# A change to a kernel

A Trainium2 kernel in raw Bass for eight cores. Each change is traced through the code before it is run; then its result is given, and at the end why.

## The inputs

From the reference program:

~~~python
kernel_name = 'mk_prb_d1_jaxref_2048_850e49'
def setup_inputs(seed: int = 0):
    np.random.seed(seed)
    _w = jnp.asarray
    def _L0_attn_setup():
        import jax, jax.numpy as jnp
        import numpy as np
        EMBED_DIM = 2048
        NUM_HEADS = 16
        HEAD_DIM = EMBED_DIM // NUM_HEADS
        KV_C = 512
        Q_C = 1536
        B, S = (2, 2048)
        SCALE = 1.0 / np.sqrt(HEAD_DIM)
        key = jax.random.key(seed)
        ks = jax.random.split(key, 6)
        init = lambda k, shape: jax.random.normal(k, shape, dtype=jnp.float32) / np.sqrt(shape[1])
        return {'x': jax.random.normal(ks[0], (B, S, EMBED_DIM), dtype=jnp.float32), 'w_dq': init(ks[1], (Q_C, EMBED_DIM)), 'w_uq': init(ks[2], (NUM_HEADS * HEAD_DIM, Q_C)), 'w_dkv': init(ks[3], (KV_C, EMBED_DIM)), 'w_ukv': init(ks[4], (2 * NUM_HEADS * HEAD_DIM, KV_C)), 'w_out': init(ks[5], (EMBED_DIM, EMBED_DIM))}
    _L0_attn_in = _L0_attn_setup()
    def _L0_ffn_setup():
        import jax, jax.numpy as jnp
        import numpy as np
        EPS = 1e-05
        def _weight_quant(w):
            scale = jnp.clip(jnp.mean(jnp.abs(w)), EPS, None)
            wq = jnp.clip(jnp.round(w / scale), -1.0, 1.0) * scale
            return w + jax.lax.stop_gradient(wq - w)
        def _act_quant(x):
            scale = 127.0 / jnp.clip(jnp.max(jnp.abs(x), axis=-1, keepdims=True), EPS, None)
            xq = jnp.clip(jnp.round(x * scale), -128.0, 127.0) / scale
            return x + jax.lax.stop_gradient(xq - x)
        def _bitlinear(x, w):
            return jnp.einsum('...i,oi->...o', _act_quant(x), _weight_quant(w))
        key = jax.random.key(seed)
        k1, k2, k3, k4 = jax.random.split(key, 4)
        d_model, d_ffn = (2048, 8192)
        B, S = (4, 2048)
        x = jax.random.normal(k1, (B, S, d_model), dtype=jnp.float32)
        w_gate = jax.random.normal(k2, (d_ffn, d_model), dtype=jnp.float32) * d_model ** (-0.5)
        w_up = jax.random.normal(k3, (d_ffn, d_model), dtype=jnp.float32) * d_model ** (-0.5)
        w_down = jax.random.normal(k4, (d_model, d_ffn), dtype=jnp.float32) * d_ffn ** (-0.5)
        return {'x': x, 'w_gate': w_gate, 'w_up': w_up, 'w_down': w_down}
    _L0_ffn_in = _L0_ffn_setup()
    _d = {
        "L0_attn_x": _L0_attn_in["x"],
        "L0_attn_w_dq": _L0_attn_in["w_dq"],
        "L0_attn_w_uq": _L0_attn_in["w_uq"],
        "L0_attn_w_dkv": _L0_attn_in["w_dkv"],
        "L0_attn_w_ukv": _L0_attn_in["w_ukv"],
        "L0_attn_w_out": _L0_attn_in["w_out"],
        "L0_ffn_w_gate": _L0_ffn_in["w_gate"],
        "L0_ffn_w_up": _L0_ffn_in["w_up"],
        "L0_ffn_w_down": _L0_ffn_in["w_down"],
    }
    _x0 = _d["L0_attn_x"]
    _d["L0_attn_x"] = jax.random.normal(jax.random.fold_in(jax.random.key(seed), 1), (2, 4096, 2048), dtype=_x0.dtype)
    del _x0
    return _d
~~~

## The kernel

This version passes the check below. Parts that the changes do not touch are left out, as marked.

~~~python
import math
import contextlib
import numpy as np
import ml_dtypes
import concourse.bass as bass
import concourse.mybir as mybir
from concourse.bass_utils import run_bass_kernel_spmd
F32 = mybir.dt.float32
BF16 = mybir.dt.bfloat16
F16 = mybir.dt.float16
I32 = mybir.dt.int32
I16 = mybir.dt.int16
AF = mybir.ActivationFunctionType
ALU = mybir.AluOpType
AX = mybir.AxisListType.X
NCORES = 8
D = 2048
FD = 16
QCD = 12
KVCD = 4
HN = 16
FF = 8192
FH = FF // 128
NK = 4608
NKC = 36
NQ = 1024
NQT = 8
SCALE = 1.0 / math.sqrt(128.0)
F16B = 1536.0
EPS = 1e-5
# ... lines 31 to 34 left out
NW = float(D) * FF
TILES = [0, 4, 1, 5, 2, 6, 3, 7] + list(range(8, NKC))
def items_of(h):
    fl = [f for j in range(9) for f in (("k", h + 1, j), ("v", h + 1, j))] if h + 1 < HN else []
    return fl[:3] + [("o", h - 1, 0)] + fl[3:] if h >= 1 else fl
FIRST_ITEMS = [f for j in range(9) for f in (("k", 0, j), ("v", 0, j))]
ALL_ITEMS = FIRST_ITEMS + [f for h in range(HN) for f in items_of(h)] + [("o", HN - 1, 0)]
# ... lines 42 to 48 stand in the diff
V_AFTER = (1, 2, 4, 5, 7, 8, 10, 11, 13, 14, 16, 17)
S_AFTER = (3, 9, 15, 22, 29)
XR = 6
H_SLOT = [(p + 2) % 4 if p < 22 else p % 2 for p in range(FH // 2 - 2)]
H_USE = [1 + H_SLOT[:p].count(s) for p, s in enumerate(H_SLOT)]
H_PREV = [max([q for q in range(p) if H_SLOT[q] == s], default=None) for p, s in enumerate(H_SLOT)]
def h_place(n):
    return (n + 4) % FH
def build_nc():
# ... lines 58 to 61 left out
    wdkv_d = nc.dram_tensor("wdkvt", [KVCD, 128, D], F32, kind="ExternalInput").ap()
    wukv_d = nc.dram_tensor("wukvT", [512, 2 * D], F32, kind="ExternalInput").ap()
    wo_d = nc.dram_tensor("wot", [FD, 128, D], F32, kind="ExternalInput").ap()
    wg_d = nc.dram_tensor("wgt", [FH, 128, D], F32, kind="ExternalInput").ap()
    wu_d = nc.dram_tensor("wut", [FH, 128, D], F32, kind="ExternalInput").ap()
    wd_d = nc.dram_tensor("wdt", [FH, 128, D], F32, kind="ExternalInput").ap()
    xot_d = nc.dram_tensor("xot", [FD, 128, NQ], F32, kind="ExternalInput").ap()
    masks_d = nc.dram_tensor("masks", [128, 128], BF16, kind="ExternalInput").ap()
    ident_d = nc.dram_tensor("identc", [128, 128], BF16, kind="ExternalInput").ap()
    cid_d = nc.dram_tensor("cidc", [1, 8], I32, kind="ExternalInput").ap()
# ... lines 72 to 78 stand in the diff
    masksb = at("masksb", [128, 128], BF16, 206)
    qcur = at("qcur", [128, 2, NQ], BF16, 0.5)
    small = {}
    off = 4.5 * KB
    for name, shape, dt in (
            ("mv", [128, NKC, 2], F32), ("lnv", [128, NKC], F32), ("rstd", [128, NKC], F32),
            ("nbias", [128, NKC], F32), ("bst", [128, 2, 4, 6], F32), ("scq", [128, 8], F32),
            ("xnmax", [128, 8], F32), ("acc3", [128, 4], F32), ("thr", [128, 16], F32),
            ("sgs", [128, 8], F32),
            ("hlow", [128, 8], F32), ("vec", [128, 4, 8], F32), ("identf", [128, 128], F32), ("auxs", [128, 16], F32),
# ... lines 89 to 94 left out
    scq, xnmax, acc3, thr = small["scq"], small["xnmax"], small["acc3"], small["thr"]
    sgs, hlow = small["sgs"], small["hlow"]
    vec, identf, auxs, cpool = small["vec"], small["identf"], small["auxs"], small["cpool"]
    onesf, cids, rcp = small["onesf"], small["cids"], small["rcp"]
# ... lines 99 to 103 left out
    otall = at("otall", [128, HN, NQ], BF16, 76)
    xrs = tuple(at("xr%d" % i, [128, D], F32, kb) for i, kb in enumerate((44, 52, 60, 68, 152, 196)))
    xnf = at("xnf", [128, 2, FD, 512], BF16, 76)
    xnofm = at("xnofm", [128, FD, NQ], BF16, 108)
    xntb = at("xntb", [128, 3, D], BF16, 140)
    qcfm = at("qcfm", [128, QCD, NQ], BF16, 140)
    wdkv = at("wdkv", [128, KVCD, FD, 128], BF16, 164)
    wring = at("wring", [128, 4, D], BF16, 180)
    xo = at("xo", [128, 2, D], F32, 60)
    sfa, sfb = at("sfa", [128, D], F32, 180), at("sfb", [128, D], F32, 188)
# ... lines 114 to 141 stand in the diff
    qrow = at("qrow", [128, NQ], F32, 136)
    hqs = (at("hqa", [128, 34, NQ], BF16, 8), at("hqb", [128, 16, NQ], BF16, 76), at("hqc", [128, 14, NQ], BF16, 108))
    hqi = (at("hqai", [128, 34, NQ], I16, 8), at("hqbi", [128, 16, NQ], I16, 76), at("hqci", [128, 14, NQ], I16, 108))
    dgd = at("dgd", [128, 8, 128], F32, 128)
    aob = at("aob", [128, 2, NQ], BF16, 132)
    td1 = at("td1", [128, 2, 4, 4, 128], BF16, 158)
    td1i = at("td1i", [128, 2, D], I16, 158)
    dst = at("dst", [128, 2, D], F32, 166)
# ... lines 150 to 153 left out
    accTw = at("accTw", [128, 3, 128], F32, 206.25)
    pp = tuple(nc.alloc_psum_tensor("pp%d" % i, [128, 1024], F32) for i in range(4))
    banks = tuple(pp[i // 2][:, 512 * (i % 2):512 * (i % 2) + 512] for i in range(8))
# ... lines 157 to 159 left out
    def sem(name):
        return stack.enter_context(nc.semaphore(name))
# ... lines 162 to 166 left out
    tp_mm, tp_v, dkv_mm, dkv_s = sem("tp_mm"), sem("tp_v"), sem("dkv_mm"), sem("dkv_s")
    xo_ld, xqn_s, xqm_v, xq_sc, xqr_s, xq_v = ((sem("xo_ld0"), sem("xo_ld1")), sem("xqn_s"), sem("xqm_v"),
                                               sem("xq_sc"), sem("xqr_s"), sem("xq_v"))
    xt_mm, xt_v, xqs_o = sem("xt_mm"), sem("xt_v"), (sem("xqs_o0"), sem("xqs_o1"))
    qp_mm, qp_ev = sem("qp_mm"), sem("qp_ev")
    f_in, p_f = (sem("f_in0"), sem("f_in1")), sem("p_f")
    p_in, p_u = tuple(sem("p_in%d" % i) for i in range(4)), sem("p_u")
    v_in, p_v = tuple(sem("v_in%d" % i) for i in range(V_RING)), sem("p_v")
    s_in, p_s = tuple(sem("s_in%d" % i) for i in range(S_RING)), sem("p_s")
    pg_in, p_g, sd_v, sd_t = (sem("pg_in0"), sem("pg_in1")), sem("p_g"), sem("sd_v"), sem("sd_t")
    kv_mm, kv_ev = sem("kv_mm"), sem("kv_ev")
    sc_mm, ex_s, pv_mm = sem("sc_mm"), sem("ex_s"), sem("pv_mm")
    rc_v, nr_v, vo_v, t0_v, qw_v, qc_v = sem("rc_v"), sem("nr_v"), sem("vo_v"), sem("t0_v"), sem("qw_v"), sem("qc_v")
    op_mm, ao_v, ao_o = sem("op_mm"), sem("ao_v"), (sem("ao_o0"), sem("ao_o1"))
    wo_in = tuple(sem("wo_in%d" % i) for i in range(6))
    xqf_in, sc_v, sc_t, sg_v, sg_mm, sg_row = (sem("xqf_in"), sem("sc_v"), sem("sc_t"), sem("sg_v"),
# ... lines 183 to 190 stand in the diff
    hq_v, hq_s = sem("hq_v"), sem("hq_s")
    d_in, dt_s, dq_v = (sem("d_in0"), sem("d_in1")), sem("dt_s"), sem("dq_v")
    d1_mm, d2_mm, ym_v, yx_v, y_v = sem("d1_mm"), sem("d2_mm"), sem("ym_v"), sem("yx_v"), sem("y_v")
    xo_in, ao_in = (sem("xo_in0"), sem("xo_in1")), (sem("ao_in0"), sem("ao_in1"))
    y_o, y_l = tuple(sem("y_o%d" % i) for i in range(4)), sem("y_l")
    scale_blocks = [w[k] for w in (wg_d, wu_d, wd_d) for k in range(FH)]
    def acc_col(k, half=0):
        return accTw[:, k // 64, 2 * (k % 64) + half:2 * (k % 64) + half + 1]
    def heads_out(bank_no):
        return pp[bank_no // 2].ap()[:, 512 * (bank_no % 2):512 * (bank_no % 2) + 387].rearrange(
            "p (b c) -> p b c", c=129)
    sums_out = (heads_out(0), heads_out(2)[:, 0:2, :], heads_out(1))
    onrm_out = (onrm[:, 0:3, :], onrm.ap().rearrange("p (a b) c -> p a b c", b=4)[:, :, 3, :], onrm[:, 4:7, :])
    def hq(n):
# ... lines 205 to 210 stand in the diff
        return hqi[part][:, n - first, :]
    def sync_prog(e):
        e.dma_start(out=identb[:], in_=ident_d).then_inc(c_id, 16)
        for it in range(XR):
# ... lines 215 to 226 left out
        for k in range(NU):
            e.wait_ge(qp_mm, 2 * (QCD + 2 * k))
            if k >= 4:
                e.wait_ge(p_u, k - 3)
            e.dma_start(out=sring[:, k % 4, :], in_=scale_blocks[NF + k]).then_inc(p_in[k % 4], 16)
        e.wait_ge(p_u, NU)
        for b in range(NV):
# ... lines 234 to 244 stand in the diff
            elif n >= 4:
                e.wait_ge(gt_s, n - 3)
            e.dma_start(out=gst[:, n % 2, :], in_=wg_d[n]).then_inc(gw_in[n % 2], 16)
            if n in (2, 3):
                e.wait_ge(t0_v, 2 * n - 2)
            elif n >= 4:
                e.wait_ge(ut_s, n - 3)
            e.dma_start(out=ust[:, n % 2, :], in_=wu_d[n]).then_inc(uw_in[n % 2], 16)
        def load_h(p):
            if p == 0:
                e.wait_ge(hs_o[0], 16 * 15)
                e.wait_ge(hs_o[1], 16 * 15)
# ... lines 257 to 263 stand in the diff
                e.wait_ge(hq_v, 2 * H_PREV[p] + 6)
            e.dma_start(out=hpair[H_SLOT[p]].ap().rearrange("p a c -> p (a c)"), in_=hs_d[p]
# ... lines 266 to 272 stand in the diff
        for p in range(9):
            load_h(p)
        load_wd(0)
# ... lines 276 to 282 left out
        def load_y(oc):
            if oc == 0:
                e.wait_ge(d1_mm, 16)
                e.wait_ge(hq_v, FH)
# ... lines 287 to 300 left out
        for oc in range(4, FD):
# ... lines 302 to 309 left out
    def pool_prog(e):
# ... lines 311 to 321 left out
        for n in range(4, QCD + FD):
# ... lines 323 to 332 left out
            if n in (5, 8, 14, 17):
                cc = (5, 8, 14, 17).index(n)
                if cc == 2:
                    e.wait_ge(xqn_s, NQT)
                e.dma_start(out=wukv[:, cc, :], in_=wukv_d[cc * 128:(cc + 1) * 128, :]).then_inc(wu_c, 16)
        e.wait_ge(qp_mm, 2 * (QCD + FD))
        for b in range(NS):
            if b >= S_RING:
# ... lines 341 to 363 stand in the diff
            if oc + 6 < FD:
                e.dma_start(out=wob[:, oc % 6, :, :].rearrange("p f c -> p (f c)"), in_=wo_d[oc + 6]
                            ).then_inc(wo_in[oc % 6], 16)
        for oc in range(FD - 1):
            e.wait_ge(y_v, oc + 1)
            e.dma_start(out=y_d[oc * 128:(oc + 1) * 128, :], in_=hst[:, oc % 4, :]).then_inc(y_o[oc % 4], 16)
        e.wait_ge(y_v, FD)
        e.dma_start(out=y_d[128 * (FD - 1):128 * FD, 0:512], in_=hst[:, 3, 0:512]).then_inc(y_o[3], 16)
# ... lines 372 to 374 left out
    def act_prog(e):
        def dkv_evac(d):
            gi, cc = divmod(d, KVCD)
            e.wait_ge(dkv_mm, d + 1)
            e.activation(out=ckv[:, cc, gi * 512:(gi + 1) * 512], in_=banks[cc], func=AF.Identity).then_inc(dkv_s, 1)
        def abs_full(k, buf, ready, n, done):
            e.wait_ge(ready, n)
            e.activation(out=buf, in_=buf, func=AF.Abs, accum_out=acc_col(k)).then_inc(done, 1)
# ... lines 383 to 417 left out
        def abs_half(i):
# ... lines 419 to 421 left out
            e.activation(out=buf, in_=buf, func=AF.Abs, accum_out=acc_col(S_FIRST + b, half)).then_inc(p_s, 1)
        pk = 0
        for h in range(HN):
            for t in range(NKC):
# ... lines 426 to 430 left out
                e.activation(out=ptile[:, n % 4, q0:512], in_=banks[3 + n % 3][:, q0:512], func=AF.Exp, scale=SCALE,
                             bias=EXPB).then_inc(ex_s, 1)
                if t in S_AFTER and pk < 2 * NS:
                    abs_half(pk)
# ... lines 435 to 457 stand in the diff
            e.activation(out=hq(n), in_=hqint(n), func=AF.Identity).then_inc(hq_s, 1)
        def tern_wd(m, out):
            e.wait_ge(d_in[m % 2], 16 * (m // 2 + 1))
            e.wait_ge(sd_v, 4)
            e.activation(out=out, in_=dst[:, m % 2, :], func=AF.Identity, scale=thr[:, 2:3]).then_inc(dt_s, 1)
# ... lines 463 to 478 left out
    def dve_prog(e):
# ... lines 480 to 551 left out
        def abs_half(i):
            b, half = divmod(i, 2)
            e.wait_ge(v_in[b % V_RING], 16 * (b // V_RING + 1))
            e.reduce_sum(out=acc_col(V_FIRST + b, half), in_=svr[:, b % V_RING, 1024 * half:1024 * half + 1024],
                         axis=AX, apply_absolute_value=True).then_inc(p_v, 1)
# ... lines 557 to 581 left out
        def normalise(h):
            e.wait_ge(pv_mm, NKC * (h + 1))
            if h >= 1:
                e.wait_ge(kv_mm, ITEM_NO["o", h - 1, 0])
                e.wait_ge(nr_v, 3 * h)
# ... lines 587 to 589 left out
            for g in range(3):
                e.wait_ge(rc_v, 3 * h + g + 1)
                e.tensor_tensor(out=onrm_out[g], in0=sums_out[g][:, :, 0:128],
                                in1=cols[g].unsqueeze(2).to_broadcast([128, 2 if g == 1 else 3, 128]), op=ALU.mult
                                ).then_inc(nr_v, 1)
        def tern_first(n, gu):
            e.wait_ge((gw_in, uw_in)[gu][n], 16)
            e.tensor_scalar(out=twi[:, n, gu, :], in0=(gst, ust)[gu][:, n, :], scalar1=thr[:, gu:gu + 1],
                            scalar2=None, op0=ALU.mult).then_inc(t0_v, 1)
# ... lines 599 to 604 stand in the diff
            e.wait_ge(p_v, 2 * NV)
            e.wait_ge(p_s, 2 * NS)
            for mi in range(2):
                e.reduce_sum(out=acc3[:, mi:mi + 1], in_=accTw[:, mi, :], axis=AX).then_inc(sc_v, 1)
            e.wait_ge(sc_t, 1)
            e.tensor_copy(out=auxs[0:1, 4:6], in_=banks[7][0:1, 0:2]).then_inc(sc_v, 1)
        def weight_rows():
            e.wait_ge(sc_t, 2)
            e.tensor_scalar(out=auxs[:, 8:10], in0=banks[7][:, 0:2], scalar1=1.0 / NW, scalar2=EPS,
                            op0=ALU.mult, op1=ALU.max).then_inc(sc_v, 1)
            e.wait_ge(sc_v, 4)
            e.reciprocal(out=thr[:, 0:2], in_=auxs[:, 8:10]).then_inc(sc_v, 1)
# ... lines 617 to 641 left out
        for h in range(HN):
            if h >= 1:
                normalise(h - 1)
            for i, f in enumerate(items_of(h)):
                item_evac(f, 6 + ITEM_NO[f] % 2)
                if i == 4:
                    q_copy(h + 1)
                if i in V_AFTER and pk < 2 * NV:
                    abs_half(pk)
# ... lines 651 to 700 stand in the diff
            if s >= 4:
                e.wait_ge(hb_in[H_SLOT[p]], 16 * H_USE[p])
            src = hst[:, s, :] if s < 4 else hpair[H_SLOT[p]][:, half, :]
            if s == 34:
                e.wait_ge(op_mm, 2 * FD)
# ... lines 706 to 708 left out
            e.tensor_tensor(out=hqint(n), in0=src, in1=qrow[:], op=ALU.mult).then_inc(hq_v, 1)
        def clip_wd(m, out, src):
            e.wait_ge(dt_s, m + 1)
            e.tensor_scalar(out=out, in0=src, scalar1=-1.0, scalar2=1.0, op0=ALU.max, op1=ALU.min).then_inc(dq_v, 1)
        def clip1(b):
            clip_wd(b, td1[:, b % 2, :, :, :].rearrange("p f o c -> p (f o c)"), td1i[:, b % 2, :])
# ... lines 715 to 726 stand in the diff
        e.tensor_scalar(out=vec[:, 1, :], in0=vec[:, 0, :], scalar1=1.0 / 127.0, scalar2=None, op0=ALU.mult
# ... lines 728 to 734 stand in the diff
        e.scalar_tensor_tensor(out=thr[:, 7:8], in0=auxs[:, 10:11], scalar=1.0 / (127.0 * 127.0),
                               in1=auxs[:, 9:10], op0=ALU.mult, op1=ALU.mult).then_inc(sd_v, 1)
        e.wait_ge(sd_v, 5)
        e.wait_ge(hx_v, 4)
        e.reciprocal(out=vec[:, 2, :], in_=vec[:, 1, :]).then_inc(hx_v, 1)
        e.tensor_scalar(out=vec[:, 3, :], in0=vec[:, 3, :], scalar1=thr[:, 7:8], scalar2=None, op0=ALU.mult
                        ).then_inc(hx_v, 1)
        e.wait_ge(hx_v, 6)
        for t in range(8):
            e.tensor_scalar(out=dgh[:, t, :], in0=identf[:], scalar1=vec[:, 2, t:t + 1], scalar2=None,
                            op0=ALU.mult).then_inc(dg_v, 1)
# ... lines 746 to 755 stand in the diff
                ao_evac(oc)
            if oc == 0:
                for s in range(4):
# ... lines 759 to 798 left out
        for oc in range(4):
# ... lines 800 to 812 left out
        for oc in range(4, FD):
# ... lines 814 to 821 left out
    def pe_prog(e):
        e.wait_ge(c_id, 16)
        for i in range(NKC + 4):
            if i < NKC:
                e.wait_ge(xn_s, i + 1)
                for half in range(2):
                    if i >= 2:
                        e.wait_ge(tp_v, 2 * (i - 2) + half + 1)
                    for f in range(8):
                        fc = 8 * half + f
                        mm = e.transpose(out=tbanks[2 * (i % 2) + half][:, f * 128:(f + 1) * 128],
                                         in_=xntb[:, i % 3, fc * 128:(fc + 1) * 128], identity=identb[:])
                    mm.then_inc(tp_mm, 1)
            if i >= 4:
# ... lines 836 to 840 left out
                for fc in range(FD):
# ... lines 842 to 844 left out
                    mm = e.matmul(out=banks[cc], lhsT=wdkv[:, cc, fc, :], rhs=rhs,
# ... lines 846 to 848 left out
        def own_transpose(it):
            e.wait_ge(xq_v, it + 1)
            for half in range(2):
                if it >= 2:
                    e.wait_ge(xt_v, 2 * (it - 2) + half + 1)
                for f in range(8):
                    fc = 8 * half + f
                    mm = e.transpose(out=tbanks[2 * (it % 2) + half][:, f * 128:(f + 1) * 128],
# ... lines 857 to 859 left out
        for n in range(QCD + FD):
# ... lines 861 to 864 left out
            for half in range(2):
# ... lines 866 to 869 left out
                for fc in range(nch):
                    mm = e.matmul(out=banks[i % 4], lhsT=wring[:, n % 4, fc * 128:(fc + 1) * 128],
# ... lines 872 to 888 left out
        def fill_mm(f, bank_no, lo, hi):
            kind, i, j = f
            if kind == "o":
                if lo == 0:
                    e.wait_ge(nr_v, 3 * (i + 1))
                out = obank if bank_no == 3 else tbanks[bank_no - 4]
                for u in range(2 * lo, 2 * hi):
                    mm = e.transpose(out=out[:, 128 * u:128 * u + 128], in_=onrm[:, u, :], identity=identb[:])
            else:
                bank = banks[bank_no]
                for u in range(lo, hi):
                    if kind == "k":
                        mm = e.matmul(out=bank, lhsT=wukv[:, u, i * 128:(i + 1) * 128],
                                      rhs=ckv[:, u, j * 512:(j + 1) * 512], start=(u == 0), stop=(u == 3))
                    else:
                        for cc in range(KVCD):
                            mm = e.matmul(out=bank[:, 128 * u:128 * u + 128],
                                          lhsT=ckv[:, cc, (4 * j + u) * 128:(4 * j + u + 1) * 128],
                                          rhs=wukv[:, cc, D + i * 128:D + (i + 1) * 128],
                                          start=(cc == 0), stop=(cc == 3))
            if hi == 4:
                mm.then_inc(kv_mm, 1)
# ... lines 911 to 948 left out
        def weigh(n):
# ... lines 950 to 958 left out
            for b in range(key % 4 if key < 8 else 0, 4):
                mm = e.matmul(out=out_block(key, b), lhsT=ptile[:, n % 4, 128 * b:128 * b + 128],
# ... lines 961 to 984 left out
        for h in range(HN):
            items = items_of(h)
            for t in range(NKC):
# ... lines 988 to 995 left out
                for i, lo, hi in todo:
                    f = items[i]
                    if lo == 0:
                        e.wait_ge(kv_ev, ITEM_NO[f] - 2)
                    fill_mm(f, 6 + ITEM_NO[f] % 2, lo, hi)
# ... lines 1001 to 1054 stand in the diff
        for b in range(16):
            e.wait_ge(dq_v, b + 1)
            for hc in range(4 * b, 4 * b + 4):
                e.wait_ge(hq_s, h_place(hc) + 1)
                for o in range(4):
                    for half in range(2):
                        mm = e.matmul(out=banks[2 * o + half], lhsT=td1[:, b % 2, hc % 4, o, :],
                                      rhs=hq(hc)[:, half * 512:(half + 1) * 512], start=(hc == 0), stop=(hc == FH - 1))
            mm.then_inc(d1_mm, 1)
        for oc in range(4, FD - 1):
            e.wait_ge(ym_v, oc - 3)
            for q in range(4):
                m = 16 + 4 * (oc - 4) + q
                e.wait_ge(dq_v, m + 1)
                for hc in range(16 * q, 16 * q + 16):
                    for half in range(2):
                        mm = e.matmul(out=banks[2 * (oc % 4) + half], lhsT=td2[:, (m - 16) % 6, hc % 16, :],
# ... lines 1072 to 1074 left out
        for half in range(2):
            for hc in range(FH):
# ... lines 1077 to 1079 left out
                mm = e.matmul(out=banks[6 + half], lhsT=td2[:, (m - 16) % 6, hc % 16, :],
# ... lines 1081 to 1128 left out
        (b0, i0), (b1, i1) = halves_of(c)
# ... lines 1130 to 1142 left out
        (b0, i0), (b1, i1) = halves_of(c)
# ... lines 1144 to 1146 left out
~~~

## The check

Each version is built for the chip and then run in the instruction-level simulator with its race detector on. The run must end, and the outputs must be finite and agree with the reference within bounds. A version can fail by a data race, a semaphore race, a deadlock, NaN or inf, wrong values, a read of memory that it has not written, or a refusal by the build. The simulator fills memory that was never written with NaN and refuses most reads of bytes that still belong to an earlier tile.

## Change 1, to the kernel above

~~~diff
--- before.py
+++ after.py
@@ -42,7 +42,7 @@
 ITEM_NO = {f: i + 1 for i, f in enumerate(ALL_ITEMS)}
 NITEM = len(ALL_ITEMS)
 LAST_FILL = ITEM_NO["v", HN - 1, 8]
-NF, NU, NV, NS = 4, 8, 83, 35
+NF, NU, NV, NS = 4, 8, 87, 35
 NG = 3 * FH - NF - NU - NV - NS
 V_FIRST, S_FIRST, G_FIRST = NF + NU, NF + NU + NV, NF + NU + NV + NS
 V_RING, S_RING = 4, 2
@@ -72,7 +72,7 @@
     y_d = nc.dram_tensor("y", [D, NQ], F32, kind="ExternalOutput").ap()
     hs_d = nc.dram_tensor("hs", [FH // 2, 128, 2 * NQ], F32).ap()
     aos_d = nc.dram_tensor("aos", [FD, 128, NQ], BF16).ap()
-    xqs_d = nc.dram_tensor("xqs", [NQT, 128, D], BF16).ap()
+    xqs_d = nc.dram_tensor("xqs", [NQT, 128, D], F16).ap()
     def at(name, shape, dt, kb):
         return nc.alloc_sbuf_tensor_at(name, shape, dt, offset=SB0 + int(kb * KB))
     identb = at("identb", [128, 128], BF16, 0)
@@ -114,28 +114,32 @@
     xnq = at("xnq", [128, D], F32, 92)
     xqi = at("xqi", [128, D], I16, 100)
     xqt = at("xqt", [128, D], BF16, 104)
-    xqf = at("xqf", [128, 2, FD, 128], BF16, 196)
+    xqf = at("xqf", [128, 2, FD, 128], F16, 196)
     sring = at("sring", [128, 4, D], F32, 108)
     svr = at("svr", [128, V_RING, D], F32, 108)
     ssr = at("ssr", [128, S_RING, D], F32, 158)
-    sgb = at("sgb", [128, 2, D], F32, 124)
+    sgb = at("sgb", [128, 2, D], F32, 182)
     kg = at("kg", [128, 2, NK], BF16, 140)
     vg = at("vg", [128, 2, NKC, 130], BF16, 175.5)
     ptile = at("ptile", [128, 4, 512], BF16, 194)
     onrm = at("onrm", [128, 8, 128], BF16, 198)
     qdyn = at("qdyn", [128, 2, 3, 512], BF16, 200)
-    xqfm = at("xqfm", [128, NQT, FD, 128], BF16, 8)
+    xqfm = at("xqfm", [128, NQT, FD, 128], F16, 108)
+    tsum = at("tsum", [128, 3, 4, 8, 128], F16, 8)
     gst = at("gst", [128, 2, D], F32, 40)
     ust = at("ust", [128, 2, D], F32, 56)
     sgrow = at("sgrow", [128, NQ], F32, 72)
-    gs = at("gs", [128, 2, NQ], F32, 108)
-    hmx = at("hmx", [128, NQ], F32, 116)
-    hmn = at("hmn", [128, NQ], F32, 120)
+    gs = at("gs", [128, 2, NQ], F32, 198)
+    hmx = at("hmx", [128, NQ], F32, 32)
+    p1s = at("p1s", [128, 2, 512], F32, 36)
+    p7s = at("p7s", [128, 512], F32, 0.5)
+    qsn = at("qsn", [128, 512], F32, 156)
     dgh = at("dgh", [128, 8, 128], F32, 124)
-    dga = at("dga", [128, 8, 128], F32, 108)
+    dga = at("dga", [128, 8, 128], F32, 32)
     wob = at("wob", [128, 6, FD, 128], BF16, 182)
-    tw = at("tw", [128, 3, 2, FD, 128], BF16, 158)
-    twi = at("twi", [128, 3, 2, FD * 128], I16, 158)
+    tw = at("tw", [128, 2, 2, FD, 128], F16, 158)
+    twi = at("twi", [128, 2, 2, FD * 128], I16, 158)
+    ws = at("ws", [128, 4, 8, 128], F16, 174)
     hst = at("hst", [128, 4, NQ], F32, 140)
     hpair = tuple(at("hpair%d" % i, [128, 2, NQ], F32, kb) for i, kb in enumerate((140, 148, 108, 116)))
     drow = at("drow", [128, NQ], F32, 0.5)
@@ -183,8 +187,11 @@
                                                sem("sg_mm"), sem("sg_row"))
     gw_in, uw_in = (sem("gw_in0"), sem("gw_in1")), (sem("uw_in0"), sem("uw_in1"))
     gt_s, ut_s, tg_v, tu_v = sem("gt_s"), sem("ut_s"), sem("tg_v"), sem("tu_v")
-    g_mm, u_mm, gs_v, si_s, h_v, hm_v = (sem("g_mm"), sem("u_mm"), sem("gs_v"), sem("si_s"),
-                                         sem("h_v"), sem("hm_v"))
+    m1, m2, m3, m4, m5, m6, m7 = tuple(sem("m%d" % i) for i in range(1, 8))
+    ws1_v, ws2_v, ws3_v, ws4_v, ts_v = sem("ws1_v"), sem("ws2_v"), sem("ws3_v"), sem("ws4_v"), sem("ts_v")
+    s1_s, s7_s, sq_s, c11_v, c21_v, c22_v = (sem("s1_s"), sem("s7_s"), sem("sq_s"), sem("c11_v"),
+                                             sem("c21_v"), sem("c22_v"))
+    gs_v, si_s, h_v, ha_s, hm_v = sem("gs_v"), sem("si_s"), sem("h_v"), sem("ha_s"), sem("hm_v")
     hs_o = (sem("hs_o0"), sem("hs_o1"))
     hb_in = tuple(sem("hb_in%d" % i) for i in range(4))
     hx_t, hx_v, dg_v, row_mm, row_v = sem("hx_t"), sem("hx_v"), sem("dg_v"), sem("row_mm"), sem("row_v")
@@ -205,6 +212,12 @@
         n = h_place(n)
         part, first = (0, 0) if n < 34 else (1, 34) if n < 50 else (2, 50)
         return hqs[part][:, n - first, :]
+    def gate_w(n, k):
+        return tw[:, n % 2, 0, 8 * k:8 * k + 8, :]
+    def up_w(n, k):
+        return tw[:, n % 2, 1, 8 * k:8 * k + 8, :]
+    def own(half, k):
+        return xqfm[:, 4 * half:4 * half + 4, 8 * k:8 * k + 8, :]
     def hqint(n):
         n = h_place(n)
         part, first = (0, 0) if n < 34 else (1, 34) if n < 50 else (2, 50)
@@ -234,11 +247,12 @@
             if b >= V_RING:
                 e.wait_ge(p_v, 2 * (b - V_RING + 1))
             e.dma_start(out=svr[:, b % V_RING, :], in_=scale_blocks[V_FIRST + b]).then_inc(v_in[b % V_RING], 16)
-        e.wait_ge(kv_ev, LAST_FILL)
+        e.wait_ge(p_v, 2 * NV)
         e.wait_ge(xqs_o[0], 64)
         e.wait_ge(xqs_o[1], 64)
         e.dma_start(out=xqfm.ap().rearrange("p t f c -> p t (f c)"), in_=xqs_d.rearrange("t p c -> p t c")
                     ).then_inc(xqf_in, 16)
+        e.wait_ge(kv_ev, LAST_FILL)
         for n in range(FH):
             if n in (2, 3):
                 e.wait_ge(t0_v, 2 * n - 3)
@@ -257,7 +271,7 @@
                 e.wait_ge(h_v, FH)
             elif p == 1:
                 e.wait_ge(hx_t, 1)
-                e.wait_ge(hm_v, 2 * FH + 1)
+                e.wait_ge(hm_v, FH)
             elif p in (2, 3):
                 e.wait_ge(hq_v, 2 * (p - 1))
             else:
@@ -266,7 +280,7 @@
                         ).then_inc(hb_in[H_SLOT[p]], 16)
         def load_wd(m):
             if m == 0:
-                e.wait_ge(u_mm, FH)
+                e.wait_ge(m3, FH)
             if m >= 2:
                 e.wait_ge(dt_s, m - 1)
             e.dma_start(out=dst[:, m % 2, :], in_=wd_d[m]).then_inc(d_in[m % 2], 16)
@@ -341,23 +355,23 @@
                 e.wait_ge(p_s, 2 * (b - S_RING + 1))
             e.dma_start(out=ssr[:, b % S_RING, :], in_=scale_blocks[S_FIRST + b]).then_inc(s_in[b % S_RING], 16)
         e.wait_ge(pv_mm, NKC * HN)
-        for oc in range(6):
-            if oc == 4:
-                e.wait_ge(kv_mm, NITEM)
-            e.dma_start(out=wob[:, oc, :, :].rearrange("p f c -> p (f c)"), in_=wo_d[oc]).then_inc(wo_in[oc], 16)
-        e.wait_ge(p_v, 2 * NV)
-        e.wait_ge(p_s, 2 * NS)
         for j in range(2):
             e.dma_start(out=sgb[:, j, :], in_=scale_blocks[G_FIRST + j]).then_inc(pg_in[j], 16)
-        for n in range(FH):
-            e.wait_ge(h_v, n + 1)
-            if n % 2 == 1 and n < FH - 4:
-                s = n // 2 % 2
-                e.dma_start(out=hs_d[n // 2], in_=hst[:, 2 * s:2 * s + 2, :].rearrange("p a c -> p (a c)")
+        for n in range(1, FH + 1):
+            if n + 1 < NG:
+                e.wait_ge(p_g, n)
+                e.dma_start(out=sgb[:, (n + 1) % 2, :], in_=scale_blocks[G_FIRST + n + 1]).then_inc(pg_in[(n + 1) % 2], 16)
+            if n == NG + 2:
+                e.wait_ge(p_g, NG)
+                for oc in range(4):
+                    e.dma_start(out=wob[:, oc, :, :].rearrange("p f c -> p (f c)"), in_=wo_d[oc]).then_inc(wo_in[oc], 16)
+            e.wait_ge(h_v, n)
+            if n % 2 == 0 and n <= FH - 4:
+                s = (n // 2 - 1) % 2
+                e.dma_start(out=hs_d[n // 2 - 1], in_=hst[:, 2 * s:2 * s + 2, :].rearrange("p a c -> p (a c)")
                             ).then_inc(hs_o[s], 16)
-            if 4 <= n < NG + 2:
-                e.wait_ge(p_g, n - 3)
-                e.dma_start(out=sgb[:, n % 2, :], in_=scale_blocks[G_FIRST + n - 2]).then_inc(pg_in[n % 2], 16)
+        for oc in range(4, 6):
+            e.dma_start(out=wob[:, oc, :, :].rearrange("p f c -> p (f c)"), in_=wo_d[oc]).then_inc(wo_in[oc], 16)
         for oc in range(FD):
             e.wait_ge(ao_v, oc + 1)
             e.dma_start(out=aos_d[oc], in_=aob[:, oc % 2, :]).then_inc(ao_o[oc % 2], 16)
@@ -435,23 +449,46 @@
                     pk += 1
         assert pk == 2 * NS
         e.wait_ge(pv_mm, NKC * HN)
-        for st in range(FH + 4):
-            if 2 <= st < FH:
-                if st >= 3:
-                    e.wait_ge(u_mm, st - 2)
-                e.wait_ge(gw_in[st % 2], 16 * (st // 2 + 1))
-                e.activation(out=twi[:, st % 3, 0, :], in_=gst[:, st % 2, :], func=AF.Identity, scale=thr[:, 0:1]
+        def h_abs(n):
+            e.wait_ge(h_v, n + 1)
+            e.activation(out=gs[:, n % 2, :], in_=hst[:, n % 4, :], func=AF.Abs).then_inc(ha_s, 1)
+        for st in range(FH + 1):
+            if st >= 2:
+                h_abs(st - 2)
+            if st < FH:
+                e.wait_ge(m1, st + 1)
+                if st >= 2:
+                    e.wait_ge(c11_v, st - 1)
+                e.activation(out=p1s[:, st % 2, :], in_=banks[6 + st % 2], func=AF.Identity).then_inc(s1_s, 1)
+                e.wait_ge(m7, st + 1)
+                if st >= 1:
+                    e.wait_ge(c22_v, st)
+                e.activation(out=p7s[:], in_=banks[4 + st % 2], func=AF.Identity).then_inc(s7_s, 1)
+            if 1 <= st < NG + 1:
+                n = st - 1
+                abs_full(G_FIRST + n, sgb[:, n % 2, :], pg_in[n % 2], 16 * (n // 2 + 1), p_g)
+            if st >= 1:
+                n = st - 1
+                e.wait_ge(gs_v, 2 * n + 2)
+                e.activation(out=gs[:, n % 2, :], in_=gs[:, n % 2, :], func=AF.Silu).then_inc(si_s, 1)
+            if st < FH:
+                e.wait_ge(m6, st + 1)
+                if st >= 1:
+                    e.wait_ge(c21_v, st)
+                e.activation(out=qsn[:], in_=banks[6 + st % 2], func=AF.Identity).then_inc(sq_s, 1)
+            if st + 2 < FH:
+                n = st + 2
+                e.wait_ge(gw_in[n % 2], 16 * (n // 2 + 1))
+                e.wait_ge(m2, n - 1)
+                e.wait_ge(ws4_v, n - 1)
+                e.activation(out=twi[:, n % 2, 0, :], in_=gst[:, n % 2, :], func=AF.Identity, scale=thr[:, 0:1]
                              ).then_inc(gt_s, 1)
-                e.wait_ge(uw_in[st % 2], 16 * (st // 2 + 1))
-                e.activation(out=twi[:, st % 3, 1, :], in_=ust[:, st % 2, :], func=AF.Identity, scale=thr[:, 1:2]
+                e.wait_ge(uw_in[n % 2], 16 * (n // 2 + 1))
+                e.wait_ge(m4, n - 1)
+                e.wait_ge(ws1_v, n - 1)
+                e.activation(out=twi[:, n % 2, 1, :], in_=ust[:, n % 2, :], func=AF.Identity, scale=thr[:, 1:2]
                              ).then_inc(ut_s, 1)
-            if 2 <= st < FH + 2:
-                n = st - 2
-                e.wait_ge(gs_v, n + 1)
-                e.activation(out=gs[:, n % 2, :], in_=gs[:, n % 2, :], func=AF.Silu).then_inc(si_s, 1)
-            if 6 <= st < NG + 6:
-                n = st - 6
-                abs_full(G_FIRST + n, sgb[:, n % 2, :], pg_in[n % 2], 16 * (n // 2 + 1), p_g)
+        h_abs(FH - 1)
         def hq_float(s):
             n = (s - 4) % FH
             e.wait_ge(hq_v, s + 1)
@@ -599,6 +636,94 @@
             e.wait_ge(t0_v, 2 * n + gu + 1)
             e.tensor_scalar(out=tw[:, n, gu, :, :].rearrange("p f c -> p (f c)"), in0=twi[:, n, gu, :],
                             scalar1=-1.0, scalar2=1.0, op0=ALU.max, op1=ALU.min).then_inc((tg_v, tu_v)[gu], 1)
+        def clip_gate(n):
+            e.wait_ge(gt_s, n - 1)
+            e.tensor_scalar(out=tw[:, n % 2, 0, :, :].rearrange("p f c -> p (f c)"), in0=twi[:, n % 2, 0, :],
+                            scalar1=-1.0, scalar2=1.0, op0=ALU.max, op1=ALU.min).then_inc(tg_v, 1)
+        def clip_up(n):
+            e.wait_ge(ut_s, n - 1)
+            e.tensor_scalar(out=tw[:, n % 2, 1, :, :].rearrange("p f c -> p (f c)"), in0=twi[:, n % 2, 1, :],
+                            scalar1=-1.0, scalar2=1.0, op0=ALU.max, op1=ALU.min).then_inc(tu_v, 1)
+        def s3_sum(n):
+            e.wait_ge(tg_v, n + 1)
+            e.wait_ge(tu_v, n + 1)
+            if n >= 1:
+                e.wait_ge(m7, n)
+            e.tensor_tensor(out=ws[:, 2, :, :], in0=gate_w(n, 0), in1=up_w(n, 0), op=ALU.subtract).then_inc(ws3_v, 1)
+        def s2_sum(n):
+            e.wait_ge(ws3_v, n + 1)
+            if n >= 1:
+                e.wait_ge(m6, n)
+                e.wait_ge(ws4_v, n)
+            e.tensor_tensor(out=ws[:, 1, :, :], in0=up_w(n, 1), in1=ws[:, 2, :, :], op=ALU.subtract).then_inc(ws2_v, 1)
+        def s1_sum(n):
+            if n >= 1:
+                e.wait_ge(m5, n)
+            e.tensor_tensor(out=ws[:, 0, :, :], in0=up_w(n, 0), in1=up_w(n, 1), op=ALU.add).then_inc(ws1_v, 1)
+        def s4_sum(n):
+            e.wait_ge(ws2_v, n + 1)
+            if n >= 1:
+                e.wait_ge(m3, n)
+            e.tensor_tensor(out=ws[:, 3, :, :], in0=gate_w(n, 1), in1=ws[:, 1, :, :], op=ALU.subtract).then_inc(ws4_v, 1)
+        def gate_first(n):
+            e.wait_ge(m2, n + 1)
+            e.wait_ge(s1_s, n + 1)
+            if n >= 2:
+                e.wait_ge(hm_v, n - 1)
+            e.tensor_tensor(out=gs[:, n % 2, 0:512], in0=banks[n % 2], in1=p1s[:, n % 2, :], op=ALU.add
+                            ).then_inc(c11_v, 1)
+        def gate_scale(n, half):
+            if half == 0:
+                e.wait_ge(c11_v, n + 1)
+                e.tensor_tensor(out=gs[:, n % 2, 0:512], in0=gs[:, n % 2, 0:512], in1=sgrow[:, 0:512], op=ALU.mult
+                                ).then_inc(gs_v, 1)
+            else:
+                e.wait_ge(m3, n + 1)
+                e.tensor_tensor(out=gs[:, n % 2, 512:1024], in0=banks[6 + n % 2], in1=sgrow[:, 512:1024], op=ALU.mult
+                                ).then_inc(gs_v, 1)
+        def up_second(n):
+            e.wait_ge(m5, n + 1)
+            e.wait_ge(s7_s, n + 1)
+            if n >= 4:
+                e.wait_ge(hs_o[n // 2 % 2], 16 * (n // 4))
+                e.wait_ge(ha_s, n - 3)
+            e.tensor_tensor(out=hst[:, n % 4, 512:1024], in0=banks[6 + n % 2], in1=p7s[:], op=ALU.add
+                            ).then_inc(c22_v, 1)
+        def up_first(n):
+            e.wait_ge(m4, n + 1)
+            e.wait_ge(sq_s, n + 1)
+            e.tensor_tensor(out=hst[:, n % 4, 0:512], in0=banks[4 + n % 2], in1=qsn[:], op=ALU.add
+                            ).then_inc(c21_v, 1)
+        def hidden(n):
+            e.wait_ge(si_s, n + 1)
+            e.wait_ge(c21_v, n + 1)
+            e.wait_ge(c22_v, n + 1)
+            e.tensor_tensor(out=hst[:, n % 4, :], in0=hst[:, n % 4, :], in1=gs[:, n % 2, :], op=ALU.mult
+                            ).then_inc(h_v, 1)
+        def largest(n):
+            e.wait_ge(ha_s, n + 1)
+            if n == 0:
+                e.tensor_copy(out=hmx[:], in_=gs[:, 0, :]).then_inc(hm_v, 1)
+            else:
+                e.wait_ge(hm_v, n)
+                e.tensor_tensor(out=hmx[:], in0=gs[:, n % 2, :], in1=hmx[:], op=ALU.max).then_inc(hm_v, 1)
+        def own_sums():
+            e.wait_ge(xqf_in, 16)
+            e.wait_ge(kv_ev, LAST_FILL)
+            e.tensor_tensor(out=tsum[:, 0, :, :, :].rearrange("p t f c -> p t (f c)"),
+                            in0=own(1, 0).rearrange("p t f c -> p t (f c)"),
+                            in1=own(0, 0).rearrange("p t f c -> p t (f c)"), op=ALU.subtract).then_inc(ts_v, 1)
+            e.wait_ge(ts_v, 1)
+            e.tensor_tensor(out=tsum[:, 1, :, :, :].rearrange("p t f c -> p t (f c)"),
+                            in0=own(1, 1).rearrange("p t f c -> p t (f c)"),
+                            in1=tsum[:, 0, :, :, :].rearrange("p t f c -> p t (f c)"), op=ALU.subtract).then_inc(ts_v, 1)
+            e.tensor_tensor(out=own(1, 0).rearrange("p t f c -> p t (f c)"),
+                            in0=own(1, 1).rearrange("p t f c -> p t (f c)"),
+                            in1=own(1, 0).rearrange("p t f c -> p t (f c)"), op=ALU.subtract).then_inc(ts_v, 1)
+            e.wait_ge(ts_v, 2)
+            e.tensor_tensor(out=tsum[:, 2, :, :, :].rearrange("p t f c -> p t (f c)"),
+                            in0=own(0, 1).rearrange("p t f c -> p t (f c)"),
+                            in1=tsum[:, 1, :, :, :].rearrange("p t f c -> p t (f c)"), op=ALU.subtract).then_inc(ts_v, 1)
         def weight_scales():
             e.wait_ge(p_f, NF)
             e.wait_ge(p_u, NU)
@@ -651,50 +776,52 @@
                     pk += 1
         assert pk == 2 * NV
         weight_scales()
+        own_sums()
         weight_rows()
-        for n in range(2):
-            tern_first(n, 0)
-            tern_first(n, 1)
+        tern_first(0, 0)
+        tern_first(0, 1)
+        s3_sum(0)
+        s2_sum(0)
+        s1_sum(0)
+        s4_sum(0)
         normalise(HN - 1)
         item_evac(("o", HN - 1, 0), 3)
-        for st in range(FH + 2):
-            if 2 <= st < FH:
-                e.wait_ge(gt_s, st - 1)
-                e.tensor_scalar(out=tw[:, st % 3, 0, :, :].rearrange("p f c -> p (f c)"), in0=twi[:, st % 3, 0, :],
-                                scalar1=-1.0, scalar2=1.0, op0=ALU.max, op1=ALU.min).then_inc(tg_v, 1)
-                e.wait_ge(ut_s, st - 1)
-                e.tensor_scalar(out=tw[:, st % 3, 1, :, :].rearrange("p f c -> p (f c)"), in0=twi[:, st % 3, 1, :],
-                                scalar1=-1.0, scalar2=1.0, op0=ALU.max, op1=ALU.min).then_inc(tu_v, 1)
+        tern_first(1, 0)
+        tern_first(1, 1)
+        for st in range(FH + 1):
+            if st == FH:
+                e.wait_ge(p_g, NG)
+                e.reduce_sum(out=acc3[:, 2:3], in_=accTw[:, 2, :], axis=AX).then_inc(sd_v, 1)
+            if st >= 1:
+                up_second(st - 1)
+            if 1 <= st < FH:
+                s1_sum(st)
+            if 2 <= st + 1 < FH:
+                clip_up(st + 1)
+            if st >= 1:
+                gate_first(st - 1)
+                up_first(st - 1)
+                gate_scale(st - 1, 0)
+            if st + 1 < FH:
+                s3_sum(st + 1)
+            if st >= 1:
+                gate_scale(st - 1, 1)
             if st >= 2:
-                n = st - 2
-                e.wait_ge(g_mm, n + 1)
-                if n >= 2:
-                    e.wait_ge(h_v, n - 1)
-                e.tensor_tensor(out=gs[:, n % 2, :], in0=pp[2 * ((n + 1) % 2)][:], in1=sgrow[:], op=ALU.mult
-                                ).then_inc(gs_v, 1)
-                e.wait_ge(si_s, n + 1)
-                e.wait_ge(u_mm, n + 1)
-                if n >= 4:
-                    e.wait_ge(hs_o[n // 2 % 2], 16 * (n // 4))
-                    e.wait_ge(hm_v, 2 * (n - 3))
-                e.tensor_tensor(out=hst[:, n % 4, :], in0=pp[2 * ((n + 1) % 2) + 1][:], in1=gs[:, n % 2, :], op=ALU.mult
-                                ).then_inc(h_v, 1)
-                e.wait_ge(h_v, n + 1)
-                if n == 0:
-                    e.tensor_copy(out=hmx[:], in_=hst[:, 0, :]).then_inc(hm_v, 1)
-                    e.tensor_copy(out=hmn[:], in_=hst[:, 0, :]).then_inc(hm_v, 1)
-                else:
-                    e.wait_ge(hm_v, 2 * n)
-                    e.tensor_tensor(out=hmx[:], in0=hst[:, n % 4, :], in1=hmx[:], op=ALU.max).then_inc(hm_v, 1)
-                    e.tensor_tensor(out=hmn[:], in0=hst[:, n % 4, :], in1=hmn[:], op=ALU.min).then_inc(hm_v, 1)
-        e.wait_ge(hm_v, 2 * FH)
-        e.scalar_tensor_tensor(out=hmx[:], in0=hmn[:], scalar=-1.0, in1=hmx[:], op0=ALU.mult, op1=ALU.max
-                               ).then_inc(hm_v, 1)
+                largest(st - 2)
+            if 1 <= st < FH:
+                s4_sum(st)
+            if st + 1 < FH:
+                s2_sum(st + 1)
+            if st >= 1:
+                hidden(st - 1)
+            if st + 2 < FH:
+                clip_gate(st + 2)
+        largest(FH - 1)
         def ao_evac(oc):
             e.wait_ge(op_mm, 2 * oc + 2)
             if oc >= 2:
                 e.wait_ge(ao_o[oc % 2], 16 * (oc // 2))
-            e.tensor_copy(out=aob[:, oc % 2, :], in_=pp[2 + oc % 2][:]).then_inc(ao_v, 1)
+            e.tensor_copy(out=aob[:, oc % 2, :], in_=pp[(oc + 1) % 2][:]).then_inc(ao_v, 1)
         def hq_round(s):
             n = (s - 4) % FH
             p, half = divmod(n, 2)
@@ -715,12 +842,11 @@
         def clip2(m):
             sl = (m - 16) % 6
             clip_wd(m, td2[:, sl, :, :].rearrange("p f c -> p (f c)"), td2i[:, sl, :])
-        e.wait_ge(p_g, NG)
-        e.reduce_sum(out=acc3[:, 2:3], in_=accTw[:, 2, :], axis=AX).then_inc(sd_v, 1)
+        ao_evac(0)
         e.wait_ge(sd_t, 1)
-        e.tensor_copy(out=auxs[0:1, 6:7], in_=pp[1][0:1, 0:1]).then_inc(sd_v, 1)
+        e.tensor_copy(out=auxs[0:1, 6:7], in_=pp[3][0:1, 0:1]).then_inc(sd_v, 1)
         e.wait_ge(hx_t, 1)
-        e.reduce_max(out=vec[:, 0, :], in_=pp[0].ap().rearrange("p (t c) -> p t c", c=128), axis=AX).then_inc(hx_v, 1)
+        e.reduce_max(out=vec[:, 0, :], in_=pp[2].ap().rearrange("p (t c) -> p t c", c=128), axis=AX).then_inc(hx_v, 1)
         e.wait_ge(hx_v, 1)
         e.tensor_tensor(out=vec[:, 0, :], in0=vec[:, 0, :], in1=hlow[:], op=ALU.max).then_inc(hx_v, 1)
         e.wait_ge(hx_v, 2)
@@ -728,7 +854,7 @@
                         ).then_inc(hx_v, 1)
         e.tensor_tensor(out=vec[:, 3, :], in0=vec[:, 0, :], in1=xnmax[:], op=ALU.mult).then_inc(hx_v, 1)
         e.wait_ge(sd_t, 2)
-        e.tensor_scalar(out=auxs[:, 10:11], in0=pp[1][:, 512:513], scalar1=1.0 / NW, scalar2=EPS,
+        e.tensor_scalar(out=auxs[:, 10:11], in0=pp[3][:, 512:513], scalar1=1.0 / NW, scalar2=EPS,
                         op0=ALU.mult, op1=ALU.max).then_inc(sd_v, 1)
         e.wait_ge(sd_v, 3)
         e.reciprocal(out=thr[:, 2:3], in_=auxs[:, 10:11]).then_inc(sd_v, 1)
@@ -746,10 +872,9 @@
         for t in range(8):
             e.tensor_scalar(out=dgd[:, t, :], in0=identf[:], scalar1=vec[:, 3, t:t + 1], scalar2=None,
                             op0=ALU.mult).then_inc(dg_v, 1)
-        ao_evac(0)
         e.wait_ge(row_mm, 1)
-        e.tensor_copy(out=qrow[:], in_=pp[0][:]).then_inc(row_v, 1)
-        e.tensor_copy(out=drow[:], in_=pp[1][:]).then_inc(row_v, 1)
+        e.tensor_copy(out=qrow[:], in_=pp[2][:]).then_inc(row_v, 1)
+        e.tensor_copy(out=drow[:], in_=pp[3][:]).then_inc(row_v, 1)
         e.wait_ge(row_v, 2)
         for oc in range(FD):
             if oc >= 1:
@@ -1001,54 +1126,99 @@
                 weigh(n)
                 if h == HN - 1:
                     scale_step(t)
+        def product(bank_no, weights, tokens, start, done):
+            for fc in range(8):
+                mm = e.matmul(out=banks[bank_no], lhsT=weights[:, fc, :], rhs=tokens[:, :, fc, :],
+                              start=(start and fc == 0), stop=(fc == 7), skip_group_check=True)
+            mm.then_inc(done, 1)
+        def prod1(n):
+            e.wait_ge(tg_v, n + 1)
+            if n >= 2:
+                e.wait_ge(gs_v, 2 * n - 2)
+            product(6 + n % 2, gate_w(n, 0), own(0, 0), True, m1)
+        def prod7(n):
+            e.wait_ge(ws3_v, n + 1)
+            if n >= 2:
+                e.wait_ge(c21_v, n - 1)
+            product(4 + n % 2, ws[:, 2, :, :], own(1, 0), True, m7)
+        def prod3(n):
+            e.wait_ge(ws4_v, n + 1)
+            e.wait_ge(c22_v, n + 1)
+            product(6 + n % 2, ws[:, 3, :, :], own(1, 1), False, m3)
+        def prod6(n):
+            e.wait_ge(ws2_v, n + 1)
+            e.wait_ge(s1_s, n + 1)
+            product(6 + n % 2, ws[:, 1, :, :], tsum[:, 1, :, :, :], False, m6)
+        def prod2(n):
+            if n >= 2:
+                e.wait_ge(c11_v, n - 1)
+            product(n % 2, gate_w(n, 1), own(0, 1), True, m2)
+        def prod4(n):
+            e.wait_ge(tu_v, n + 1)
+            e.wait_ge(s7_s, n + 1)
+            product(4 + n % 2, up_w(n, 1), tsum[:, 2, :, :, :], False, m4)
+        def prod5(n):
+            e.wait_ge(ws1_v, n + 1)
+            e.wait_ge(sq_s, n + 1)
+            product(6 + n % 2, ws[:, 0, :, :], tsum[:, 0, :, :, :], False, m5)
         e.wait_ge(xqf_in, 16)
+        e.wait_ge(kv_ev, NITEM - 1)
+        e.wait_ge(ts_v, 4)
+        e.wait_ge(sg_row, 2)
         for n in range(FH):
-            for gu in range(2):
-                e.wait_ge((tg_v, tu_v)[gu], n + 1)
-                if n >= 2:
-                    e.wait_ge((gs_v, h_v)[gu], n - 1)
-                elif n == 1:
-                    e.wait_ge((nr_v, kv_ev)[gu], (3 * HN, NITEM)[gu])
-                b0 = 4 * ((n + 1) % 2) + 2 * gu
-                for fc in range(FD):
-                    for half in range(2):
-                        mm = e.matmul(out=banks[b0 + half], lhsT=tw[:, n % 3, gu, fc, :],
-                                      rhs=xqfm[:, 4 * half:4 * half + 4, fc, :],
-                                      start=(fc == 0), stop=(fc == FD - 1))
-                mm.then_inc((g_mm, u_mm)[gu], 1)
-                if n == 0 and gu == 0:
-                    fill_mm(("o", HN - 1, 0), 3, 0, 4)
+            prod1(n)
+            prod7(n)
+            if n >= 1:
+                prod3(n - 1)
+            else:
+                fill_mm(("o", HN - 1, 0), 3, 0, 4)
+            prod6(n)
+            prod2(n)
+            prod4(n)
+            prod5(n)
+        def out_half(oc, half):
+            for ic in range(FD):
+                mm = e.matmul(out=banks[2 * ((oc + 1) % 2) + half], lhsT=wob[:, oc % 6, ic, :],
+                              rhs=otall[:, ic, half * 512:(half + 1) * 512],
+                              start=(ic == 0), stop=(ic == FD - 1))
+            mm.then_inc(op_mm, 1)
         def out_proj(oc):
             e.wait_ge(wo_in[oc % 6], 16 * (oc // 6 + 1))
             if oc >= 2:
                 e.wait_ge(ao_v, oc - 1)
-            for half in range(2):
-                for ic in range(FD):
-                    mm = e.matmul(out=banks[4 + 2 * (oc % 2) + half], lhsT=wob[:, oc % 6, ic, :],
-                                  rhs=otall[:, ic, half * 512:(half + 1) * 512],
-                                  start=(ic == 0), stop=(ic == FD - 1))
-                mm.then_inc(op_mm, 1)
-        e.wait_ge(h_v, FH - 1)
-        out_proj(0)
+            out_half(oc, 0)
+            out_half(oc, 1)
+        e.wait_ge(kv_ev, NITEM)
+        e.wait_ge(wo_in[0], 16)
+        out_half(0, 0)
+        prod3(FH - 1)
+        out_half(0, 1)
+        e.wait_ge(c11_v, FH)
+        e.wait_ge(wo_in[1], 16)
+        out_half(1, 0)
         e.wait_ge(h_v, FH)
         e.wait_ge(sd_v, 1)
-        e.matmul(out=pp[1][0:1, 0:1], lhsT=onesf[:, 0:1], rhs=acc3[:, 2:3], start=True, stop=True).then_inc(sd_t, 1)
-        e.wait_ge(hm_v, 2 * FH + 1)
+        e.matmul(out=pp[3][0:1, 0:1], lhsT=onesf[:, 0:1], rhs=acc3[:, 2:3], start=True, stop=True).then_inc(sd_t, 1)
+        e.wait_ge(hm_v, FH)
         for t in range(8):
-            mm = e.transpose(out=pp[0][:, t * 128:(t + 1) * 128], in_=hmx[:, t * 128:(t + 1) * 128], identity=identf[:])
+            mm = e.transpose(out=pp[2][:, t * 128:(t + 1) * 128], in_=hmx[:, t * 128:(t + 1) * 128], identity=identf[:])
         mm.then_inc(hx_t, 1)
+        out_half(1, 1)
         e.wait_ge(sd_v, 2)
-        e.matmul(out=pp[1][:, 512:513], lhsT=onesf[0:1, :], rhs=auxs[0:1, 6:7], start=True, stop=True).then_inc(sd_t, 1)
-        out_proj(1)
+        e.matmul(out=pp[3][:, 512:513], lhsT=onesf[0:1, :], rhs=auxs[0:1, 6:7], start=True, stop=True).then_inc(sd_t, 1)
+        e.wait_ge(wo_in[2], 16)
+        e.wait_ge(ao_v, 1)
+        out_half(2, 0)
         e.wait_ge(dg_v, 16)
         for half in range(2):
-            e.matmul(out=banks[half], lhsT=onesf[:],
+            e.matmul(out=banks[4 + half], lhsT=onesf[:],
                      rhs=dgh[:, 4 * half:4 * half + 4, :].rearrange("p t c -> p (t c)"), start=True, stop=True)
         for half in range(2):
-            mm = e.matmul(out=banks[2 + half], lhsT=onesf[:],
+            mm = e.matmul(out=banks[6 + half], lhsT=onesf[:],
                           rhs=dgd[:, 4 * half:4 * half + 4, :].rearrange("p t c -> p (t c)"), start=True, stop=True)
         mm.then_inc(row_mm, 1)
-        for oc in range(2, FD):
+        out_half(2, 1)
+        for oc in range(3, FD):
             out_proj(oc)
         e.wait_ge(ao_v, FD)
         e.wait_ge(row_v, 2)
~~~

### Trace

1. The hunks in order.
   - `NV` goes 83 to 87, so `NG` becomes 192-4-8-87-35 = 58.
   - `xqs_d`, `xqf`, `xqfm`, `tw` become F16.
   - New or moved buffers: `sgb` 182, `xqfm` 108, `tsum` 8, `gs` 198, `hmx` 32, `p1s` 36, `p7s` 0.5, `qsn` 156, `dga` 32, `tw`/`twi` with two slots, `ws` 174.
   - Semaphores `m1`..`m7`, `ws1_v`..`ws4_v`, `ts_v`, `s1_s`, `s7_s`, `sq_s`, `c11_v`, `c21_v`, `c22_v`, `ha_s` are added.
   - Sync: `xqfm` loads after `p_v`, and later waits use `m3` and `hm_v`.
   - Pool: `sgb`, `hs_d` and `wob` transfers are rescheduled.
   - ScalarE, VectorE and TensorE: the gate/up stage becomes a seven-product Strassen-Winograd scheme, and the output projection moves to banks 0 to 3.

2. Algebra. With A = [g0 g1; u0 u1] and B columns `own(half, k)`: S3 = g0-u0, S2 = u1-S3, S1 = u0+u1, S4 = g1-S2. T1 = B12-B11 and T2 = B22-T1. `tsum[:, 2]` is B21-T2, and `own(1,0)` becomes B22-B12.
   Bank 6+n%2 accumulates P1, P6, P5, P3, and bank 4+n%2 holds P7 then P4. Gate first is P2+P1, up first is (P7+P4)+(P1+P6), up second is (P1+P6+P5)+P7, gate second is P1+P6+P5+P3. All four are right. The operands are small integers, exact in F16.

3. Accumulation bits. Does a later product with `start=False` add? Each bank starts with `start and fc == 0` on P1 or P7, and P6, P5, P3 and P4 then add. The Trainium skill's PSUM page says a matmul without `first_mm` accumulates where the bit is set and that a synchronised read in mid-group is allowed. The reads are guarded: `prod6` waits `s1_s`, `prod5` waits `sq_s`, `prod3` waits `c22_v`, `prod4` waits `s7_s`.

4. Bank reuse. `prod1(2)` waits `gs_v` 2, which is both halves of `gate_scale(0)`, the last reader of bank 6. `prod7(2)` waits `c21_v` 1; `prod2(2)` waits `c11_v` 1. For n=0, bank 0 was read by `normalise(15)`, and the o-fill between `prod7(0)` and `prod2(0)` waits `nr_v` 48. Banks 6 and 7 are covered by `kv_ev` NITEM-1 and `sg_row` 2.

5. Is there a cycle of waits? At VectorE st=0, `s3_sum(1)` needs `m7` 1, `s2_sum(1)` needs `m6` 1, and `clip_gate(2)` needs `gt_s` 1. ScalarE st=0 gives that after `m2` 1 and `ws4_v` 1, neither needing a later VectorE step.
   At st=30, `up_second(29)` needs `m5` 30, and `s3_sum(31)` needs `m7` 31, which needs `ws3_v` 31 and `c21_v` 29, both earlier. `gate_scale(29,1)` needs `m3` 30, whose `c22_v` 30 has just been given. `hidden(29)` needs `si_s` 30, available once ScalarE passes `m7` 31 and `gs_v` 60. No cycle appears.
   At st=64 no new weights are needed, and `prod3(63)` is issued after `out_half(0, 0)`. That needs `kv_ev` NITEM and `wo_in[0]`. Pool gives the latter at n=60, after `p_g` 58, so it does not wait for the last hidden row.

6. Early overlays. `xqfm` spans 108 to 140, exactly the `svr` ring; sync waits `p_v` 2*NV before loading. `own_sums` waits `xqf_in` and `kv_ev` LAST_FILL before writing `tsum` at 8 to 32. `dga` at 32 belongs to the scaling work in partly omitted code, so its exact write line is not judged.
   `ws` at 174 to 182 meets `vg` slot 0 (175.5 to about 184.6) while head 15, if it uses slot 1, is still being weighted. Slot 0 is then head 14, and `normalise(14)` has waited `pv_mm` 36*15. `tw` at 158 to 174 meets `ssr`, covered by `p_s` 2*NS in `weight_scales`.

7. Two weight slots. ScalarE writes `twi[:, n%2, 0]` after `m2` n-1 and `ws4_v` n-1, and the up half after `m4` n-1 and `ws1_v` n-1. Readers of gate n-2 are P1, P2, S3, S4; readers of up n-2 are P4, S1, S2, S3. TensorE order and the `ws4_v` chain (already waited by ScalarE) cover the rest.

8. Pool's scale ring. At n, `p_g` n is awaited before index n+1 goes to the slot of n-1. At n=56 the last index, 57, is loaded. At n=60 `p_g` 58 is awaited, then `wob` slots 0 to 3 (182 to 198) replace `sgb`. That closes. Stores at even n up to 60 give 30 transfers, 15 per `hs_o`, matching the 16*15 waits in `load_h(0)`.

9. `wob` slots 4 and 5. A slot is 16*128*2 = 4096 bytes, so slot 4 is 198 to 202 and slot 5 is 202 to 206 KB. `gs` at 198 has two slots of 1024*4 = 4096 bytes: `gs[:, 0]` is 198 to 202 and `gs[:, 1]` is 202 to 206. The pairs coincide byte for byte. Is the last use of `gs` over before the load?
   Pool's last loop trip is n=64: `e.wait_ge(h_v, n)`, with no store since 64 > 60. Then `for oc in range(4, 6)` starts both loads with no further wait.
   `h_v` 64 is given by `hidden(63)`. But ScalarE's closing `h_abs(FH - 1)` waits that same `h_v` 64 and then writes `gs[:, 63 % 2, :]`, which is slot 1. VectorE's `largest(FH - 1)` waits `ha_s` 64 and then reads slot 1.

10. Could something else order these? Pool waits neither `ha_s` 64 nor `hm_v` 64 before the loads. ScalarE and VectorE wait on no `wo_in` there. `h_v` 64 merely releases both sides. So the DMA write of `wob[:, 5]` is unordered with the `Abs` write and with the maximum's read of the same 4 KB. The Trainium skill's overview page calls unsynchronised concurrent access to one memory a real hazard, with engines ordered only by semaphores.
    Slot 4 is different: `largest(62)` precedes `hidden(63)` on VectorE's in-order queue, and `h_abs(62)` precedes `largest(62)` through `ha_s` 63. Only slot 5 is exposed.

11. The remaining tail. `load_h(0)` overwrites `xqfm` after `h_v` 64, which implies `m3` 64, the last product. `load_h(1)` also waits `hx_t` and `hm_v` 64. `load_wd(0)` writes over `tw` and `ws` after `m3` 64. `ao_evac(0)` writes `aob` inside the old `xqfm` after `op_mm` 2, given by `out_half(0, 1)`, which follows `prod3(63)` in TensorE order. Banks 0 and 1 for `out_half(1, ...)` wait `c11_v` 64. `pp[2]` and `pp[3]` wait `h_v` 64. These close.

12. Weighing. No refusal, cycle or arithmetic fault was found. The one fault is the load of `wob` slot 5 over `gs` slot 1, released by the same `h_v` 64 that releases `h_abs(63)`. The lack of order is in the program on every schedule, and a race detector would be expected to report it near the end of the hidden stage, before wrong values could be compared.

Verdict before the run: it fails with a data race (chance of passing: 4 in 100).

### Result

The version failed with a data race.

~~~text
RaceCondition: Single-core race (core 0)
WRITE(wob_108) without proper synchronization with prior op WRITE(gs_101) which is Activation instruction #1321, but this WRITE is only synchronized with Activation instructions through #1320. The current op is SDMA packets on SWDGE queue 0 (qPoolDynamic) engines 0,1,2,3,4,5,6,7,8,9,10,11,12,13,14,15 (#176 on engine 0).
Prior Instruction I-9695 : ACT Activation out=[dt.float32@gs_101_set+1024:[[2048, 128], [1, 1024]]] in=[dt.float32@hst_112_set+3072:[[4096, 128], [1, 1024]], 0, 1, 0] func=ActivationFunctionType.Abs  update:S[ha_s]++1
Current Instruction I-29011 :  PL DMACopy out=[dt.bfloat16@wob_108_set+10240:[[12288, 128], [1, 2048]]] in=[dt.float32@wot_set+1310720:[[2048, 128], [1, 2048]]] queue=qPoolDynamic mode=Copy oob_is_err=True cce_op=AluOpType.bypass single_packet=False ant_dge_precooked=False  update:S[wo_in5]+=16
~~~

## Trying a fix

Step 9 of the trace already found this fault. WRITE(wob_108) at +10240 is slot 5 (5 * 2048 elements), filled from `wo_d[5]`; WRITE(gs_101) at +1024 is `gs[:, 1, :]`, written by `h_abs(FH - 1)`. Pool must wait for `hm_v` at `FH`, since `largest(FH - 1)` also reads it.

~~~diff
--- before.py
+++ after.py
@@ -371,4 +371,5 @@
                 e.dma_start(out=hs_d[n // 2 - 1], in_=hst[:, 2 * s:2 * s + 2, :].rearrange("p a c -> p (a c)")
                             ).then_inc(hs_o[s], 16)
+        e.wait_ge(hm_v, FH)
         for oc in range(4, 6):
             e.dma_start(out=wob[:, oc, :, :].rearrange("p f c -> p (f c)"), in_=wo_d[oc]).then_inc(wo_in[oc], 16)
~~~

`hm_v` reaches 64 only after `largest(63)`, which itself waits for `ha_s` 64, so one wait orders both loads after the `Abs` write and the last read of `gs`. That count needs nothing from the two loads, and `out_half(0, 0)` to `out_half(2, 1)` use slots 0 to 2 only, so no cycle arises. The remaining risk is a fault in the output tail or a value outside its bound, which the early stop may have hidden. Chance of passing: 86 in 100.

The patched version passed the check.

The pass confirms that `e.wait_ge(hm_v, FH)` orders the slot 5 load after `h_abs(63)` and `largest(63)`; the patched version was not run on a chip. It cures the fault and undoes no part of the change. It gives up one overlap: slot 4, whose old `gs[:, 0]` bytes `h_v` 64 already covers, also waits for the last maximum.

## Why change 1 failed

The deciding rule is that a count which releases an engine's last accesses of a buffer cannot also order the load that overwrites it after them; where nothing else orders the two, the load needs a count given after them. It follows from the message and the code. Before the change `gs` stood at 108 KB, apart from `wob`, so no wait between them was needed.

On a chip it could harm: the Trainium skill's page "Trainium Architecture — The Big Picture" says engines meet only through semaphores and calls unsynchronised access to one memory a real hazard. The Abs could spoil weights or the load could spoil the maximum (not run).

The trace in hindsight. The forecast before the first run was right, by the real cause. Steps 9 and 10 decided it.

Step 11 is false in "`load_wd(0)` writes over `tw` and `ws`": slot 0 of `dst` is 166 to 174 KB, only `tw`; `ws` at 174 to 182 is slot 1, first written by `load_wd(1)`. Step 3 is false, if read for all banks, in "Each bank starts with `start and fc == 0` on P1 or P7": P2 also starts banks 0 and 1 with `True`.

Step 6 left `dga` open and took head 15's `vg` slot only as a condition; step 2's integer claim rests on left-out lines. The patched version passing the simulator shows no fault at these places there; it does not show which slot head 15 uses, and it says nothing of a chip.

To carry over. When a buffer is moved under another that is loaded later, list its last accesses after the event the load waits for, and check that the wait follows the final one, here the reader's `hm_v` and not the `h_v` that starts it.
